# Third shared-expert unit moved ahead of the expert loop, expert pipeline deepened by one stage, loop trip counts loaded earlier

A Trainium2 kernel in raw Bass, reviewed for correctness before it was run.

## The reference

~~~python
import numpy as np
import jax
import jax.numpy as jnp
def _softmax(x, axis=-1):
    return jax.nn.softmax(x, axis=axis)
def _gelu(x):
    return jax.nn.gelu(x, approximate=True)
def _silu(x):
    return jax.nn.silu(x)
def _sigmoid(x):
    return jax.nn.sigmoid(x)
def _layernorm(x, axis=-1, eps=1e-05):
    m = jnp.mean(x, axis=axis, keepdims=True)
    v = jnp.var(x, axis=axis, keepdims=True)
    return (x - m) / jnp.sqrt(v + eps)
def _scatter_add(tgt, idx, src, axis=0):
    return tgt.at[idx].add(src)
def _segment_sum(src, seg, n):
    return jax.ops.segment_sum(src, seg, n)
kernel_name = 'mk_xattn_ffn_d1_seqx_r8_1d90e1'
def setup_inputs(seed: int=0):
    np.random.seed(seed)
    _w = jnp.asarray
    def _rec_inputs():
        import jax
        import jax.numpy as jnp
        _rk = jax.random.key(seed)
        x = 0.5 + 0.2887 * jax.random.normal(jax.random.fold_in(_rk, 1), (4, 256, 256), jnp.float32)
        _lenS = 256 - jax.random.randint(jax.random.fold_in(_rk, 7), (4,), 0, max(1, 256 // 4) + 1, jnp.int32)
        _lenS2 = 256 - jax.random.randint(jax.random.fold_in(_rk, 8), (4,), 0, max(1, 256 // 4) + 1, jnp.int32)
        _ctx_512P = jax.random.normal(jax.random.fold_in(_rk, 11), (4, 16, 64), jnp.float32)
        _ctx_512c = jax.random.dirichlet(jax.random.fold_in(_rk, 511), 0.3 * jnp.ones((16,), jnp.float32), (4, 256))
        _ctx_512t = jnp.einsum('bsk,bkd->bsd', _ctx_512c, _ctx_512P)
        _ctx_512t = _ctx_512t * jax.lax.rsqrt(jnp.mean(jnp.square(_ctx_512t)) + 1e-12) * 0.953939
        ctx_512 = 7.22013e-05 + 1.00017 * (_ctx_512t + 0.3 * jax.random.normal(jax.random.fold_in(_rk, 611), (4, 256, 64), jnp.float32))
        _validS = jnp.arange(256)[None, :] < _lenS[:, None]
        _validS2 = jnp.arange(256)[None, :] < _lenS2[:, None]
        _causal = jnp.tril(jnp.ones((256, 256), dtype=bool))
        mask_SxS2_bk1 = jnp.broadcast_to(_validS2[0:1, :], (256, 256))
        mask_BxS2_bf0 = jnp.logical_not(jnp.ones((4, 256), dtype=bool))
        return (x, ctx_512, mask_SxS2_bk1, mask_BxS2_bf0)
    x, ctx_512, mask_SxS2_bk1, mask_BxS2_bf0 = _rec_inputs()
    def _L0_xattn_setup():
        import jax, jax.numpy as jnp
        import numpy as np
        B, S, H = (8, 256, 64)
        key = jax.random.key(seed)
        kq, kk, kqc, kwq, kwk = jax.random.split(key, 5)
        q = jax.random.normal(kq, (B, S, H), dtype=jnp.float32)
        k = jax.random.normal(kk, (B, S, H), dtype=jnp.float32)
        qc_score = jax.random.uniform(kqc, (B, S, S), dtype=jnp.float32)
        attn_mask = jnp.triu(jnp.ones((S, S), dtype=bool), k=1)
        key_padding_mask = jnp.zeros((B, S), dtype=bool)
        scale = 1.0 / np.sqrt(H)
        Wq = jax.random.normal(kwq, (H, H), dtype=jnp.float32) * scale
        Wk = jax.random.normal(kwk, (H, H), dtype=jnp.float32) * scale
        bq = jnp.zeros((H,), dtype=jnp.float32)
        bk = jnp.zeros((H,), dtype=jnp.float32)
        return {'q': q, 'k': k, 'attn_mask': attn_mask, 'key_padding_mask': key_padding_mask, 'qc_score': qc_score, 'Wq': Wq, 'bq': bq, 'Wk': Wk, 'bk': bk}
    _L0_xattn_all = _L0_xattn_setup()
    _L0_xattn_in = {k: v for k, v in _L0_xattn_all.items() if k in ('Wq', 'bq', 'Wk', 'bk')}
    del _L0_xattn_all
    def _L0_ffn_setup():
        import jax, jax.numpy as jnp
        import numpy as np
        B, T, D, E, F, K, ND = (2, 32, 256, 64, 64, 4, 4)
        H = F * K
        N_SHARED = 2
        key = jax.random.key(seed)
        ks = jax.random.split(key, 12)
        s = lambda k, shape: jax.random.normal(k, shape, jnp.float32) * 0.02
        x = jax.random.normal(ks[0], (B, T, D), jnp.float32)
        Wr = s(ks[1], (E, D))
        router_bias = jnp.zeros((E,), jnp.float32)
        affinity = s(ks[2], (E, ND))
        te_W1 = s(ks[3], (D // 2, D))
        te_b1 = jnp.zeros((D // 2,), jnp.float32)
        te_W2 = s(ks[4], (ND, D // 2))
        te_b2 = jnp.zeros((ND,), jnp.float32)
        Wg = s(ks[5], (E, D, F))
        Wu = s(ks[6], (E, D, F))
        Wd = s(ks[7], (E, F, D))
        Sg = s(ks[8], (N_SHARED, D, H))
        Su = s(ks[9], (N_SHARED, D, H))
        Sd = s(ks[10], (N_SHARED, H, D))
        return dict(x=x, Wr=Wr, router_bias=router_bias, affinity=affinity, te_W1=te_W1, te_b1=te_b1, te_W2=te_W2, te_b2=te_b2, Wg=Wg, Wu=Wu, Wd=Wd, Sg=Sg, Su=Su, Sd=Sd)
    _L0_ffn_all = _L0_ffn_setup()
    _L0_ffn_in = {k: v for k, v in _L0_ffn_all.items() if k in ('Wr', 'router_bias', 'affinity', 'te_W1', 'te_b1', 'te_W2', 'te_b2', 'Wg', 'Wu', 'Wd', 'Sg', 'Su', 'Sd')}
    del _L0_ffn_all
    return {'x': x, 'ctx_512': ctx_512, 'mask_SxS2_bk1': mask_SxS2_bk1, 'mask_BxS2_bf0': mask_BxS2_bf0, 'L0_xattn_Wq': _L0_xattn_in['Wq'], 'L0_xattn_bq': _L0_xattn_in['bq'], 'L0_xattn_Wk': _L0_xattn_in['Wk'], 'L0_xattn_bk': _L0_xattn_in['bk'], 'L0_ffn_Wr': _L0_ffn_in['Wr'], 'L0_ffn_router_bias': _L0_ffn_in['router_bias'], 'L0_ffn_affinity': _L0_ffn_in['affinity'], 'L0_ffn_te_W1': _L0_ffn_in['te_W1'], 'L0_ffn_te_b1': _L0_ffn_in['te_b1'], 'L0_ffn_te_W2': _L0_ffn_in['te_W2'], 'L0_ffn_te_b2': _L0_ffn_in['te_b2'], 'L0_ffn_Wg': _L0_ffn_in['Wg'], 'L0_ffn_Wu': _L0_ffn_in['Wu'], 'L0_ffn_Wd': _L0_ffn_in['Wd'], 'L0_ffn_Sg': _L0_ffn_in['Sg'], 'L0_ffn_Su': _L0_ffn_in['Su'], 'L0_ffn_Sd': _L0_ffn_in['Sd']}
def reference(x, ctx_512, mask_SxS2_bk1, mask_BxS2_bf0, L0_xattn_Wq, L0_xattn_bq, L0_xattn_Wk, L0_xattn_bk, L0_ffn_Wr, L0_ffn_router_bias, L0_ffn_affinity, L0_ffn_te_W1, L0_ffn_te_b1, L0_ffn_te_W2, L0_ffn_te_b2, L0_ffn_Wg, L0_ffn_Wu, L0_ffn_Wd, L0_ffn_Sg, L0_ffn_Su, L0_ffn_Sd):
    import jax
    import jax.numpy as jnp
    def _L0_xattn_ref(q, k, attn_mask, key_padding_mask, qc_score, Wq, bq, Wk, bk):
        import jax, jax.numpy as jnp
        import numpy as np
        B, S, H = (8, 256, 64)
        qp = jnp.einsum('bsh,oh->bso', q, Wq) + bq
        kp = jnp.einsum('bth,oh->bto', k, Wk) + bk
        scaling = jnp.asarray(float(H) ** (-0.5), dtype=qp.dtype)
        scores = jnp.einsum('bsh,bth->bst', qp, kp) * scaling
        scores = scores * qc_score
        mask = attn_mask[None, :, :] | key_padding_mask[:, None, :]
        scores = jnp.where(mask, -jnp.inf, scores)
        return jax.nn.softmax(scores, axis=-1)
    def _L0_ffn_ref(x, Wr, router_bias, affinity, te_W1, te_b1, te_W2, te_b2, Wg, Wu, Wd, Sg, Su, Sd):
        import jax, jax.numpy as jnp
        import numpy as np
        B, T, D, E, F, K, ND = (2, 32, 256, 64, 64, 4, 4)
        H = F * K
        N_SHARED = 2
        b, t, d = x.shape
        n = b * t
        flat = x.reshape(n, d)
        xm = x.mean(axis=1)
        h1 = jax.nn.gelu(xm @ te_W1.T + te_b1, approximate=False)
        task_dist = jax.nn.softmax(h1 @ te_W2.T + te_b2, axis=-1)
        dom = task_dist @ affinity.T
        logits = (flat @ Wr.T).reshape(b, t, E) + 0.5 * dom[:, None, :]
        logits = logits.reshape(n, E)
        scores = jax.nn.softmax(logits, axis=-1)
        _, topk_idx = jax.lax.top_k(logits + router_bias, K)
        topk_scores = jnp.take_along_axis(scores, topk_idx, axis=-1)
        topk_scores = topk_scores / (topk_scores.sum(-1, keepdims=True) + 1e-08)
        combine = jnp.zeros((n, E), x.dtype).at[jnp.arange(n)[:, None], topk_idx].add(topk_scores)
        g = jnp.einsum('nd,edf->enf', flat, Wg)
        u = jnp.einsum('nd,edf->enf', flat, Wu)
        h = jax.nn.silu(g) * u
        hw = h * combine.T[:, :, None]
        out = jnp.einsum('enf,efd->nd', hw, Wd)
        for i in range(Sg.shape[0]):
            sh = jax.nn.silu(flat @ Sg[i]) * (flat @ Su[i])
            out = out + sh @ Sd[i]
        return out.reshape(b, t, d)
    x = x + _L0_xattn_ref(ctx_512, ctx_512, mask_SxS2_bk1, mask_BxS2_bf0, _layernorm(x, axis=-1), L0_xattn_Wq, L0_xattn_bq, L0_xattn_Wk, L0_xattn_bk)
    x = x + _L0_ffn_ref(_layernorm(x, axis=-1), L0_ffn_Wr, L0_ffn_router_bias, L0_ffn_affinity, L0_ffn_te_W1, L0_ffn_te_b1, L0_ffn_te_W2, L0_ffn_te_b2, L0_ffn_Wg, L0_ffn_Wu, L0_ffn_Wd, L0_ffn_Sg, L0_ffn_Su, L0_ffn_Sd)
    return x
_drawn_inputs = setup_inputs
def setup_inputs(seed=0):
    import zlib
    import numpy as np
    out = dict(_drawn_inputs(seed))
    spreads = {'L0_xattn_bq': (0.0, 0.8),
     'L0_xattn_bk': (0.0, 0.8),
     'L0_ffn_router_bias': (0.0, 0.8),
     'L0_ffn_te_b1': (0.0, 2.0),
     'L0_ffn_te_b2': (0.0, 2.0)}
    factors = {'L0_ffn_Wr': 7.691,
     'L0_ffn_affinity': 8.0,
     'L0_ffn_te_W1': 182.265,
     'L0_ffn_te_W2': 8.0,
     'L0_ffn_Wg': 7.189,
     'L0_ffn_Wu': 7.097,
     'L0_ffn_Wd': 7.109,
     'L0_ffn_Sg': 6.796,
     'L0_ffn_Su': 6.7,
     'L0_ffn_Sd': 6.72}
    for name, (base, spread) in spreads.items():
        noise = np.random.default_rng([zlib.crc32(name.encode()), seed]).standard_normal(out[name].shape)
        drawn = base * np.exp(spread * noise) if base else spread * noise
        out[name] = jnp.asarray(drawn.astype(out[name].dtype))
    for name, factor in factors.items():
        out[name] = (out[name] * factor).astype(out[name].dtype)
    return out
~~~

## The kernel before

This version passed the check below.

Parts that the change does not touch are left out, as marked.

~~~python
from contextlib import ExitStack
import concourse.bass as bass
from concourse import mybir
F32 = mybir.dt.float32
F16 = mybir.dt.float16
BF16 = mybir.dt.bfloat16
I32 = mybir.dt.int32
U32 = mybir.dt.uint32
U8 = mybir.dt.uint8
ALU = mybir.AluOpType
ACT = mybir.ActivationFunctionType
AX = mybir.AxisListType
P = 128
B, S, D = 4, 256, 256
H = 64
E, F, K, ND = 64, 64, 4, 4
NSH, HSH = 2, 256
N = B * S
NT = N // P
TPB = S // P
DC = D // P
HB = P // 2
NP = E // 2
OT = 16
MAXOV = 32
NG = 2 * MAXOV
ND2 = (NP + OT) // 2
SLOTS = (NP + MAXOV) * P
STEP = N
NJ = NT * K
GJ = 2 * K
BIG = 1e30
SENTINEL = -3e38
CHOSEN = 3e38
ROUND = 12582912.0
SKIP = 5001.0
EPS = 1e-5
XD = 3
XB = 2 * XD
YD = 3
GROUP_W = DC * 2 * F + D // 2
G0, G1 = 0, DC * 2 * F
LG_BANK = (4, 6)
NC = 8
EARLY = 2
NR = NJ // GJ
def build_xattn_moe(nc, x, proj, amask, kmask, router, task, b2, rbias, shared, w, out):
    z_dram = nc.dram_tensor("z_rows", (N, D), F32, kind="Internal").ap()
    y_dram = nc.dram_tensor("y_slots", (SLOTS, D), I32, kind="Internal").ap()
    with ExitStack() as ctx:
        def sb(name, shape, dt=F32):
            return ctx.enter_context(nc.sbuf_tensor(name, shape, dt))
        def sem(name):
            return ctx.enter_context(nc.semaphore(name))
        w_sb = sb("w_sb", [P, E, GROUP_W])
        wgu_v = w_sb[:, :, G0:G1].rearrange("p e (c n) -> p e c n", c=DC)
        shared_sb = sb("shared_sb", [P, NSH * 2 * DC * HSH + NSH * DC * D])
        sgu_sb = shared_sb[:, 0:NSH * 2 * DC * HSH].rearrange("p (i g c h) -> p i g c h", i=NSH, g=2, c=DC)
        sd_sb = shared_sb[:, NSH * 2 * DC * HSH:].rearrange("p (q d) -> p q d", d=D)
        proj_sb = sb("proj_sb", [P, N + 2 * H + 2])
# ... lines 61 to 76 left out
        qkT = sb("qkT", [P, 2, N])
        sgu_v = qkT[:, :, :].rearrange("p a (r n) -> p a r n", r=2)
        sc = sb("sc", [P, 2, TPB, S])
        kneg = z[:, 0:B, :].rearrange("p b t -> p (b t)")
        aneg = z[:, B:B + TPB, :]
        xg = sb("xg", [P, XB, D])
        xgT = sb("xgT", [P, 2, 2, DC, P])
        sg = sb("sg", [P, 2, 2, F])
        hh = sb("hh", [P, 2, 2, 2, F])
        hT = sb("hT", [P, 2, 2, P])
        ysb = sb("ysb", [P, YD, 2, D])
        tok_now = sb("tok_now", [P, 2], U32)
        ident = sb("ident", [P, P])
# ... lines 90 to 147 left out
        banks = ctx.enter_context(nc.psum_tensor("pb", [P, 8, 512], F32))
# ... lines 149 to 176 left out
        xT_ps, xT_sb, tok_set, gu_ps, silu_ok, h_ok, hT_ps, hT_sb, y_ps, y_sb = (
            sem("xT_ps"), sem("xT_sb"), sem("tok_set"), sem("gu_ps"), sem("silu_ok"), sem("h_ok"), sem("hT_ps"),
            sem("hT_sb"), sem("y_ps"), sem("y_sb"))
        zeroed = sem("zeroed")
        y_out = [sem(f"y_out{n}") for n in range(YD)]
        back = [sem(f"back{n}") for n in range(NC)]
        pick_ok, w_step = sem("pick_ok"), sem("w_step")
        down_ps, mixed, shared_in, out_ok = sem("down_ps"), sem("mixed"), sem("shared_in"), sem("out_ok")
        def x_rows(dram, b):
            return dram[b * S:(b + 1) * S, :].rearrange("(c p) d -> p c d", p=P)
        def turn_count(eng):
            eng.wait_ge(turns_step, 3)
            return eng.value_load(turns[0:1, 0:1], min_val=1, max_val=(MAXOV - OT) // 2)
        units = [(0, 0, 0), (0, 0, 1), (0, 1, 0), (1, 0, 0), (1, 1, 0), (0, 1, 1), (1, 0, 1), (1, 1, 1)]
        block = ctx.enter_context(nc.Block())
        @block.sync
        def _(sp):
            sp.dma_start(proj_sb[0:H, :], proj).then_inc(ld_proj, 16)
            sp.dma_start(xs[:, 0:TPB, :], x_rows(x, 0)).then_inc(ld_x[0], 16)
            sp.dma_start(kmask_sb[:, :], kmask.partition_broadcast(P)).then_inc(ld_kmask, 16)
            sp.dma_start(amask_sb[:, :, :], amask.rearrange("(c p) t -> p c t", p=P)).then_inc(ld_mask, 16)
            for b in range(1, B):
                sp.dma_start(xs[:, TPB * b:TPB * (b + 1), :], x_rows(x, b)).then_inc(ld_x[b], 16)
            sp.dma_start(router_sb[:, :], router).then_inc(ld_router, 16)
            sp.dma_start(aff_sb[:, :], task).then_inc(ld_task, 16)
            sp.dma_start(b2_sb[:, :], b2.partition_broadcast(B)).then_inc(ld_b2, 16)
            sp.dma_start(rb_sb[:, :], rbias.partition_broadcast(P)).then_inc(ld_rb, 16)
            sp.dma_start(shared_sb[:, :], shared).then_inc(ld_shared, 16)
            def load_weights(n):
                sp.dma_start(w_sb[:, 8 * n:8 * (n + 1), :], w[8 * n:8 * (n + 1), :, :].rearrange("e p n -> p e n")).then_inc(ld_w[n], 16)
            for n in range(4):
                load_weights(n)
            for b in range(B):
                sp.wait_ge(z_ok, TPB * (b + 1))
                sp.dma_start(x_rows(z_dram, b), z[:, TPB * b:TPB * (b + 1), :]).then_inc(z_out, 16)
                load_weights(4 + b)
            def store(at, ring):
                return sp.dma_start(y_dram[at, :].rearrange("(i p) d -> p i d", p=P), ysb[:, ring, :, :].bitcast(I32))
            def experts_of(place):
                _, vals = nc.values_load_multi_w_load_instructions(
                    group_e[0:1, place], engines=[mybir.EngineType.SP], min_val=0, max_val=E - 1,
                    skip_runtime_bounds_check_because="VectorE has bounded the expert of every group by E - 1")
                return list(vals)
            def reload(entry, expert):
                return sp.dma_start(w_sb[:, entry, :], w[bass.ds(expert, 1), :, :].rearrange("o p n -> p (o n)"))
            for d in range(ND2):
                sp.wait_ge(y_sb, d + 1)
                store(slice(2 * d * P, 2 * (d + 1) * P), d % YD).then_inc(y_out[d % YD], 16)
                if d == 0:
                    sp.wait_ge(at_ok, 2)
                if d < OT + 2 and d % 2 == 0:
                    pair = experts_of(slice(2 * d, 2 * d + 4))
                if d < OT + 2:
                    for h in range(2):
                        reload(2 * d + h, pair[2 * (d % 2) + h]).then_inc(ld_over[d // 2], 16)
            n_turns = turn_count(sp)
            with sp.Fori(0, n_turns) as turn:
                sp.wait_ge(y_sb, turn + (ND2 + 1))
                store(bass.ds(turn * (2 * P) + 2 * ND2 * P, 2 * P), ND2 % YD).then_inc(y_out[ND2 % YD], 16)
                later = experts_of(bass.ds(turn * 4 + (2 * OT + 4), 4))
                for h in range(4):
                    reload(2 * OT + h, later[h]).then_inc(ld_over[OT // 2], 16)
            sp.wait_ge(mixed, K)
            sp.wait_ge(ld_over[OT // 2], n_turns * 64 + 64)
            for i in range(NT):
                sp.wait_ge(mixed, (i + 1) * K)
                sp.wait_ge(shared_in, i + 1)
                sp.dma_start(out[i * P:(i + 1) * P, :], xs[:, i, :]).then_inc(out_ok, 16)
            sp.wait_ge(out_ok, 16 * NT)
        @block.gpsimd
        def _(pool):
# ... lines 248 to 254 left out
            g.iota(e_step[:, :], [[STEP, E]], base=0, channel_multiplier=0, allow_small_or_imprecise_dtypes=True).then_inc(step_ok, 1)
            pool.wait_ge(const_ok, 3)
            g.affine_select(out=ident[:, :], in_=ident[:, :], compare_op=ALU.not_equal, fill=1.0, base=0,
                            pattern=[[-1, P]], channel_multiplier=1).then_inc(const_ok, 1)
            g.affine_select(out=tri[:, :], in_=ones_bf[:, :], compare_op=ALU.is_ge, fill=0.0, base=0,
                            pattern=[[1, P]], channel_multiplier=-1).then_inc(const_ok, 1)
            g.memset(tri_less[:, :], float(HB)).then_inc(const_ok, 1)
            pool.wait_ge(const_ok, 8)
            g.affine_select(out=tri_less[:, :], in_=tri_less[:, :], compare_op=ALU.is_gt, fill=0.0, base=0,
                            pattern=[[1, E]], channel_multiplier=-1).then_inc(const_ok, 1)
            def add_masks(b):
                if b == 0:
                    pool.wait_ge(aneg_ok, 1)
                    pool.wait_ge(mask_ok, 1)
                g.tensor_tensor(mb[:, :, b, :], aneg, kneg[:, b * S:(b + 1) * S].unsqueeze(1).broadcast_to([P, TPB, S]),
                                ALU.add).then_inc(mask_ok, 1)
            for b in range(B):
                t = slice(TPB * b, TPB * (b + 1))
                pool.wait_ge(var1, b + 1)
                g.tensor_tensor(rstd1[:, t], veps[:, 0, t], mhalf[:, t], ALU.pow).then_inc(rstd1_ok, 1)
                if b >= 1:
# ... lines 276 to 279 left out
            for b in range(B):
                pool.wait_ge(var2, b + 1)
                t = slice(TPB * b, TPB * (b + 1))
                g.tensor_tensor(rstd2[:, t], veps[:, 1, t], mhalf[:, t], ALU.pow).then_inc(rstd2_ok, 1)
            pool.wait_ge(lmax_ok, 1)
            g.tensor_tensor(logit[:, :, :], logit[:, :, :], lmax[:, :].unsqueeze(2).broadcast_to([P, NT, E]),
                            ALU.subtract).then_inc(lsub_ok, 1)
            pool.wait_ge(z_out, 16 * B)
            pool.wait_ge(zeroed, 1)
            pool.wait_ge(tok_step, 3)
            for t in range(2 * ND2):
                n = t % XB
                if t >= XB:
                    pool.wait_ge(xT_ps, t // 2 - XD + 1)
                if t == NP:
                    pool.wait_ge(tok_step, 5)
                which = tok[:, t:t + 1] if t < NP else tok_over[:, t - NP:t - NP + 1]
                g.indirect_dma_start(xg[:, n, :], None, z_dram, bass.IndirectOffsetOnAxis(ap=which, axis=0),
                                     bounds_check=N - 1, oob_is_err=False).then_inc(got[n], 16)
            pool.wait_ge(xT_ps, ND2 - XD + 1)
            turn_no = ctx.enter_context(pool.register("turn_no"))
            pool.reg_mov(turn_no, 1)
            n_turns = turn_count(pool)
            with pool.Fori(0, n_turns) as _:
                pool.wait_ge(tok_set, turn_no)
                pool.reg_add(turn_no, turn_no, 1)
                for i in range(2):
                    n = 2 * (ND2 % XD) + i
                    g.indirect_dma_start(xg[:, n, :], None, z_dram, bass.IndirectOffsetOnAxis(ap=tok_now[:, i:i + 1], axis=0),
                                         bounds_check=N - 1, oob_is_err=False).then_inc(got[n], 16)
            for n in range(YD):
                more = n_turns * 16 if n == ND2 % YD else 0
                pool.wait_ge(y_out[n], more + 16 * ((ND2 - 1 - n) // YD + 1))
            last_row = n_turns * (2 * P) + (2 * ND2 * P - 1)
            pool.wait_ge(slotf, 5)
            for j in range(NJ):
                if j >= NC:
                    pool.wait_ge(mixed, j - NC + 1)
                g.indirect_dma_start(z[:, j % NC, :].bitcast(I32), None, y_dram,
                                     bass.IndirectOffsetOnAxis(ap=slot_i[:, 0, j:j + 1].bitcast(U32), axis=0),
                                     bounds_check=last_row, oob_is_err=False).then_inc(back[j % NC], 16)
        def evac_zT(act, b):
            act.wait_ge(zT_ps, b + 1)
            for c in range(DC):
                nc.scalar.activation(zT[:, c, b * S:(b + 1) * S], pb[b][:, c * S:(c + 1) * S], ACT.Identity,
                                     accum_out=zsum[:, c, b:b + 1]).then_inc(zT_sb, 1)
        @block.scalar
        def _(act):
            a = nc.scalar
            for blk in range(2):
                if blk == 1:
                    act.wait_ge(ld_mask, 16)
                    a.activation(aneg, amask_sb[:, :, :], ACT.Identity, scale=-BIG).then_inc(aneg_ok, 1)
                act.wait_ge(proj_ps, blk + 1)
                for w in range(2):
                    a.activation(qkT[0:H, w, blk * 512:(blk + 1) * 512], pb[blk][w * H:(w + 1) * H, :], ACT.Identity,
                                 bias=proj_sb[0:H, N + 2 * H + w:N + 2 * H + w + 1]).then_inc(qk_sb, 1)
            def centre(b):
                act.wait_ge(nmr1_ok, b + 1)
                for i in range(TPB * b, TPB * (b + 1)):
                    a.activation(qc[:, i, :], xs[:, i, :], ACT.Identity, bias=nmr1[:, i:i + 1], scale=rstd1[:, i:i + 1]).then_inc(qc_ok, 1)
            def normalise(b):
                act.wait_ge(nmr2_ok, b + 1)
                for c in range(TPB):
                    i = TPB * b + c
                    a.activation(z[:, i, :], xs[:, i, :], ACT.Identity, bias=nmr2[:, i:i + 1], scale=rstd2[:, i:i + 1]).then_inc(z_ok, 1)
            centre(0)
            centre(1)
# ... lines 348 to 366 left out
            act.wait_ge(task_dve, 3)
            a.activation(tl[:, 1, :], tl[:, 0, :], ACT.Exp, bias=ts_[:, 1:2], accum_out=ts_[:, 2:3]).then_inc(task_exp, 1)
            for half in range(2):
                act.wait_ge(lb_ok, 2 + half)
                a.activation(logit[:, 4 * half:4 * half + 4, :],
                             pb[LG_BANK[half]][:, 0:4 * E].rearrange("p (i e) -> p i e", e=E), ACT.Identity).then_inc(logit_sb, 1)
            act.wait_ge(lsub_ok, 1)
            a.activation(logit[:, :, :], logit[:, :, :], ACT.Exp).then_inc(lexp_ok, 1)
            def unit(n):
                act.wait_ge(unit_ps, n + 1)
                if n >= 2:
                    act.wait_ge(unit_h, n - 1)
                bank = 2 * (n % 2)
                a.activation(sgu_v[:, 0, n % 2, :], pb[bank][:, :], ACT.Silu).then_inc(unit_sb, 1)
                if n < EARLY:
                    a.activation(sgu_v[:, 1, n % 2, :], pb[bank + 1][:, :], ACT.Identity).then_inc(unit_sb, 1)
            def value(r, tiles, base):
                n = r % 2
                act.wait_ge(onehot, 2 * (base + r) + 1)
                if base + r >= 2:
                    act.wait_ge(listed, base + r - 1)
                for c in range(GJ // K):
                    i = r * GJ // K + c
                    a.activation(oh_val[:, n, 0:tiles, c * K:(c + 1) * K], oh_tile[:, n, 0:tiles, c * K:(c + 1) * K], ACT.Identity,
                                 scale=tok_no[:, i:i + 1]).then_inc(valued, 1)
            unit(0)
            for r in range(NR):
                value(r, NP, 0)
            for n in range(1, EARLY):
                unit(n)
            def gate(d, n):
                act.wait_ge(gu_ps, d + 1)
                a.activation(sg[:, n, :, :], pb[2 + n][:, 0:4 * F].rearrange("p (i f) -> p i f", i=2)[:, :, 0:F], ACT.Silu).then_inc(silu_ok, 1)
            def evac_hT(d, n):
                act.wait_ge(hT_ps, d + 1)
                a.activation(hT[:, n, :, :], pb[2 + n][:, 256:512].rearrange("p (i n) -> p i n", i=2), ACT.Identity).then_inc(hT_sb, 1)
            def evac_y(d, ring):
                act.wait_ge(y_ps, d + 1)
                for i in range(2):
                    ins = a.activation(ysb[:, ring, i, :].rearrange("p (h c) -> p h c", h=2), banks[:, 4:6, i * P:(i + 1) * P], ACT.Identity)
                ins.then_inc(y_sb, 1)
            for d in range(ND2):
                if d >= 2:
                    act.wait_ge(h_ok, d - 1)
                gate(d, d % 2)
                if d >= 1:
                    if d > YD:
                        act.wait_ge(y_out[(d - 1) % YD], 16 * ((d - 1) // YD))
                    evac_y(d - 1, (d - 1) % YD)
                if d >= 2:
                    act.wait_ge(y_ps, d - 1)
                evac_hT(d, d % 2)
                if d < NR:
                    value(d, MAXOV, NR)
            act.wait_ge(y_out[(ND2 - 1) % YD], 16 * ((ND2 - 1) // YD))
            evac_y(ND2 - 1, (ND2 - 1) % YD)
            n_turns = turn_count(act)
            with act.Fori(0, n_turns) as turn:
                d, n, ring = turn + ND2, ND2 % 2, ND2 % YD
                act.wait_ge(h_ok, d)
                gate(d, n)
                act.wait_ge(y_ps, d)
                evac_hT(d, n)
                act.wait_ge(y_out[ring], turn * 16 + 16 * (ND2 // YD))
                evac_y(d, ring)
            for n in range(EARLY, len(units)):
                unit(n)
        @block.vector
        def _(dve):
            v = nc.vector
            v.memset(xg[:, :, :], 0.0).then_inc(zeroed, 1)
            v.memset(group_e[:, :], 0).then_inc(at_ok, 1)
            v.memset(tok_over[:, MAXOV:], 0).then_inc(tok_step, 1)
            def stats(b):
                t = slice(TPB * b, TPB * (b + 1))
# ... lines 442 to 576 left out
            def tokens(dst, src, tiles, rounds, step):
                dve.wait_ge(listed, rounds)
                v.tensor_scalar(empty[:, 0:tiles], src, 0.0, SKIP, ALU.is_equal, ALU.mult).then_inc(tok_step, 1)
                dve.wait_ge(tok_step, step + 1)
                v.scalar_tensor_tensor(dst, src, -1.0, empty[:, 0:tiles], ALU.add, ALU.add).then_inc(tok_step, 1)
            def needs():
                dve.wait_ge(count_ps, 1)
# ... lines 584 to 646 left out
                pk = pick[:, :].rearrange("p (i k) -> p i k", k=K)
                v.tensor_reduce(zden[:, 1, :], pk, AX.X, ALU.add).then_inc(w_step, 1)
                dve.wait_ge(w_step, 2)
                v.scalar_tensor_tensor(zden[:, 2, :], zden[:, 0, :], 1e-8, zden[:, 1, :], ALU.mult, ALU.add).then_inc(w_step, 1)
                dve.wait_ge(w_step, 3)
                v.reciprocal(zden[:, 0, :], zden[:, 2, :]).then_inc(w_step, 1)
                dve.wait_ge(w_step, 4)
                v.tensor_tensor(wgt[:, :].rearrange("p (i k) -> p i k", k=K), pk,
                                zden[:, 0, :].unsqueeze(2).broadcast_to([P, NT, K]), ALU.mult).then_inc(w_step, 1)
            def unit(n):
                i, hc, blk = units[n]
                dve.wait_ge(unit_sb, 2 * n + 2 if n < EARLY else EARLY + n + 1)
                u = sgu_v[:, 1, n % 2, :] if n < EARLY else pb[2 * (n % 2) + 1][:, :]
                v.tensor_tensor(hsh[:, 2 * i + hc, blk * 512:(blk + 1) * 512], sgu_v[:, 0, n % 2, :], u,
                                ALU.mult).then_inc(unit_h, 1)
            for n in range(EARLY):
                unit(n)
            def evac_xT(d, n):
                dve.wait_ge(xT_ps, d + 1)
                v.tensor_copy(xgT[:, n, :, :, :].rearrange("p i c n -> p (i c n)"), pb[n][:, :]).then_inc(xT_sb, 1)
            def hidden(d, n):
                dve.wait_ge(silu_ok, d + 1)
                up = pb[2 + n][:, 0:4 * F].rearrange("p (i f) -> p i f", i=2)[:, :, F:2 * F]
                for k in range(2):
                    ins = v.tensor_tensor(hh[:, n, :, k, :], sg[:, n, :, :], up, ALU.mult)
                ins.then_inc(h_ok, 1)
            evac_xT(0, 0)
            evac_xT(1, 1)
            for d in range(ND2):
                if d >= 2:
                    dve.wait_ge(hT_ps, d - 1)
                hidden(d, d % 2)
                if d + 2 < ND2:
                    dve.wait_ge(gu_ps, d + 1)
                    evac_xT(d + 2, d % 2)
                if d == 0:
                    group_experts()
                if d < NR:
                    one_hot(d, MAXOV, lanes, NR, NP)
                if d == NR:
                    dve.wait_ge(lexp_ok, 1)
                    dve.wait_ge(z_out, 16 * B)
                    v.tensor_reduce(zden[:, 0, :], logit[:, :, :], AX.X, ALU.add).then_inc(w_step, 1)
                    tokens(tok_over[:, 0:MAXOV], pb[6][:, 192:192 + MAXOV], MAXOV, 2 * NR, 3)
                    dve.wait_ge(tok_step, 5)
                    v.tensor_copy(tok_now[:, :], tok_over[:, OT:OT + 2]).then_inc(tok_set, 1)
                if NR < d <= NR + NJ // 2:
                    pick_choice(2 * (d - NR - 1))
                    pick_choice(2 * (d - NR - 1) + 1)
                if d == NR + NJ // 2 + 1:
                    weights_of_choices()
            n_turns = turn_count(dve)
            with dve.Fori(0, n_turns) as turn:
                d, n = turn + ND2, ND2 % 2
                dve.wait_ge(gu_ps, d)
                evac_xT(d, n)
                v.tensor_copy(tok_now[:, :], tok_over[:, bass.ds(turn * 2 + (OT + 2), 2)]).then_inc(tok_set, 1)
                dve.wait_ge(hT_ps, d)
                hidden(d, n)
            def add_choice(j):
                i, k = j // K, j % K
                dve.wait_ge(back[j % NC], 16 * (j // NC + 1))
                if k:
                    dve.wait_ge(mixed, j)
# ... lines 711 to 714 left out
            def add_shared(i):
                dve.wait_ge(down_ps, i + 1)
                dve.wait_ge(mixed, min(K * (i + 1), NJ - 1))
                v.tensor_tensor(xs[:, i, :], pb[4 + i % 4][:, 0:D], xs[:, i, :], ALU.add).then_inc(shared_in, 1)
            unit(EARLY)
            unit(EARLY + 1)
            dve.wait_ge(w_step, 5)
            for i in range(NT):
                for j in range(i * K, (i + 1) * K):
                    if j == NJ - 1:
                        add_shared(NT - 3)
                        add_shared(NT - 2)
                        add_shared(NT - 1)
                    add_choice(j)
                if EARLY + 2 + i < len(units):
                    unit(EARLY + 2 + i)
                if 2 <= i < NT - 1:
                    add_shared(i - 2)
        @block.tensor
        def _(pe):
            t = nc.tensor
            pe.wait_ge(ld_proj, 16)
            for blk in range(2):
                t.matmul(pb[blk][:, :], proj_sb[0:H, N:N + 2 * H], proj_sb[0:H, blk * 512:(blk + 1) * 512],
                         start=True, stop=True).then_inc(proj_ps, 1)
            for b in range(B):
                pe.wait_ge(qk_sb, 2 * (b // 2 + 1))
                for c in range(TPB):
                    q0 = b * S + c * P
                    ins = t.matmul(pb[4 + b][:, c * S:(c + 1) * S], qkT[0:H, 0, q0:q0 + P], qkT[0:H, 1, b * S:(b + 1) * S],
                                   start=True, stop=True)
                ins.then_inc(score_ps, 1)
            pe.wait_ge(const_ok, 9)
            def logits(b):
                pe.wait_ge(zT_sb, DC * (b + 1))
                if b == 0:
                    pe.wait_ge(ld_router, 16)
                if b % 2 == 0:
                    pe.wait_ge(score_x, LG_BANK[b // 2] - 3)
                for c in range(TPB):
                    i = TPB * b + c
                    for h in range(DC):
                        t.matmul(pb[LG_BANK[b // 2]][:, i % 4 * E:(i % 4 + 1) * E], zT[:, h, i * P:(i + 1) * P], wr_sb[:, h, :],
                                 start=(i % 4 == 0 and h == 0), stop=False, skip_group_check=True)
            def unit(n, g, halves=(0, 1)):
                i, hc, blk = units[n]
                if n == 0 and g == 0 and 0 in halves:
                    pe.wait_ge(ld_shared, 16)
                if 2 <= n < EARLY + 2:
                    pe.wait_ge(unit_sb, 2 * (n - 1))
                elif n >= EARLY + 2:
                    pe.wait_ge(unit_h, n - 1)
                for h in halves:
                    ins = t.matmul(pb[2 * (n % 2) + g][:, :], sgu_sb[:, i, g, h, hc * P:(hc + 1) * P],
                                   zT[:, h, blk * 512:(blk + 1) * 512], start=(h == 0), stop=(h == DC - 1),
                                   skip_group_check=True)
                if g and 1 in halves:
                    ins.then_inc(unit_ps, 1)
            for b in range(B):
                pe.wait_ge(z_ok, TPB * (b + 1))
                for h in range(DC):
                    for c in range(TPB):
                        i = TPB * b + c
                        ins = t.transpose(pb[b][:, h * S + c * P:h * S + (c + 1) * P], z[:, i, h::DC], ident[:, :])
                ins.then_inc(zT_ps, 1)
                if b >= 1:
                    logits(b - 1)
            pe.wait_ge(zT_sb, DC * B)
            pe.wait_ge(score_x, B)
            for h in range(DC):
                ins = t.matmul(pb[5][:, 0:B], te1_sb[:, h, :], zsum[:, h, :], start=(h == 0), stop=(h == DC - 1))
            ins.then_inc(h1_ps, 1)
            pe.wait_ge(h1_ok, 1)
            t.matmul(pb[5][0:B, 16:16 + ND], h1[:, :], te2_sb, start=True, stop=True).then_inc(tl_ps, 1)
# ... lines 789 to 793 left out
            for b in range(B):
                ins = t.matmul(pb[LG_BANK[b // 2]][:, b % 2 * TPB * E:(b % 2 + 1) * TPB * E].rearrange("p (i e) -> p i e", e=E),
                               tdT[:, b:b + 1].broadcast_to([ND, P]), aff_sb[:, :].unsqueeze(1).broadcast_to([ND, TPB, E]),
                               start=False, stop=(b % 2 == 1), skip_group_check=True)
                if b % 2:
                    ins.then_inc(logit_ps, 1)
            unit(0, 0)
            pe.wait_ge(step_ok, 1)
            pe.wait_ge(score_x, B)
# ... lines 803 to 806 left out
            for i in range(NT - 1):
                ins = t.matmul(pb[7][:, (i + 1) * E:].rearrange("p (i e) -> p i e", e=E), ones_bf[:, :],
                               chosen[:, i, :].unsqueeze(1).broadcast_to([P, NT - 1 - i, E]),
                               start=False, stop=(i == NT - 2), skip_group_check=True)
            ins.then_inc(rank_ps, 1)
            pe.wait_ge(logit_sb, 2)
            for i in range(NT):
                ins = t.matmul(pb[5][0:E, 0:P], chosen[:, i, :], ones_bf[:, :], start=(i == 0), stop=(i == NT - 1))
            ins.then_inc(count_ps, 1)
            unit(0, 1)
            unit(1, 0)
            def list_tokens(r, tiles, base, col):
                pe.wait_ge(onehot, 2 * (base + r + 1))
                pe.wait_ge(valued, 2 * (base + r + 1))
                for j in range(GJ):
                    ins = t.matmul(pb[6][:, col:col + tiles], oh_lane[:, r % 2, :, j], oh_val[:, r % 2, 0:tiles, j],
                                   start=(r == 0 and j == 0), stop=(r == NR - 1 and j == GJ - 1), skip_group_check=True)
                ins.then_inc(listed, 1)
            for r in range(NR):
                list_tokens(r, NP, 0, 128)
# ... lines 827 to 832 left out
            t.matmul(pb[5][0:1, 260:261], need_bf[:, 0:1], ones_bf[0:E, 0:1], start=True, stop=True,
                     skip_group_check=True).then_inc(base_ps, 1)
            unit(1, 1)
            def split_x(d, n, ring):
                for i in range(2):
                    for h in range(DC):
                        ins = t.transpose(pb[n][:, (i * DC + h) * P:(i * DC + h + 1) * P], xg[:, 2 * ring + i, h::DC], ident[:, :])
                ins.then_inc(xT_ps, 1)
            def gate_up(d, n, entry):
                for i in range(2):
                    for c in range(DC):
                        for h in range(2):
                            own = slice(h * HB, (h + 1) * HB)
                            ins = t.matmul(pb[2 + n][own, i * 2 * F:(i + 1) * 2 * F], xgT[:, n, i, c, own], wgu_v[:, entry + 2 * i + h, c, :],
                                           start=(c == 0), stop=(c == DC - 1), skip_group_check=True)
                ins.then_inc(gu_ps, 1)
            def turn_h(d, n):
                for i in range(2):
                    ins = t.transpose(pb[2 + n][:, 256 + i * P:256 + (i + 1) * P], hh[:, n, i, :, :].rearrange("p k f -> p (k f)"), ident[:, :])
                ins.then_inc(hT_ps, 1)
            def down(d, n, entry):
                for i in range(2):
                    for h in range(2):
                        own = slice(h * HB, (h + 1) * HB)
                        for r in range(2):
                            rows = slice(r * HB, (r + 1) * HB)
                            ins = t.matmul(pb[4 + r][own, i * P:(i + 1) * P], hT[rows, n, i, own], w_sb[rows, entry + 2 * i + h, G1:],
                                           start=True, stop=True, skip_group_check=True)
                ins.then_inc(y_ps, 1)
            def entry_of(d):
                return 4 * d if d < NP // 2 else 4 * d - 2 * NP
            def x_here(d):
                for i in range(2):
                    pe.wait_ge(got[2 * (d % XD) + i], 16 * (d // XD + 1))
            pe.wait_ge(unit_sb, 2)
            x_here(0)
            split_x(0, 0, 0)
            x_here(1)
            split_x(1, 1, 1)
            pe.wait_ge(unit_sb, 2 * EARLY)
            for d in range(ND2):
                pe.wait_ge(xT_sb, d + 1)
                if d >= 2:
                    pe.wait_ge(hT_sb, d - 1)
                if d < NP // 2:
                    if d % 2 == 0:
                        pe.wait_ge(ld_w[d // 2], 16)
                else:
                    pe.wait_ge(ld_over[d - NP // 2], 64)
                gate_up(d, d % 2, entry_of(d))
                if d + 2 < ND2:
                    x_here(d + 2)
                    split_x(d + 2, d % 2, (d + 2) % XD)
                if d >= 1:
                    pe.wait_ge(hT_sb, d)
                    if d >= 2:
                        pe.wait_ge(y_sb, d - 1)
                    down(d - 1, (d - 1) % 2, entry_of(d - 1))
                pe.wait_ge(h_ok, d + 1)
                turn_h(d, d % 2)
                if d == 0:
                    pe.wait_ge(cmp_ok, 2)
                    pe.wait_ge(slot_ok, 1)
                    t.matmul(pb[7][0:1, 0:NG], ones_bf[0:E, 0:1], cmp[:, :], start=True, stop=True,
                             skip_group_check=True).then_inc(expert_ps, 1)
                if 1 <= d <= NR:
                    list_tokens(d - 1, MAXOV, NR, 192)
            pe.wait_ge(hT_sb, ND2)
            pe.wait_ge(y_sb, ND2 - 1)
            down(ND2 - 1, (ND2 - 1) % 2, entry_of(ND2 - 1))
            n_turns = turn_count(pe)
            with pe.Fori(0, n_turns) as turn:
                d, n = turn + ND2, ND2 % 2
                for i in range(2):
                    pe.wait_ge(got[2 * (ND2 % XD) + i], turn * 16 + 16 * (ND2 // XD + 1))
                pe.wait_ge(xT_sb, d)
                split_x(d, n, ND2 % XD)
                pe.wait_ge(ld_over[OT // 2], turn * 64 + 64)
                pe.wait_ge(hT_sb, d)
                pe.wait_ge(xT_sb, d + 1)
                gate_up(d, n, 2 * OT)
                pe.wait_ge(h_ok, d + 1)
                turn_h(d, n)
                pe.wait_ge(turns_step, 3)
                pe.wait_ge(hT_sb, d + 1)
                pe.wait_ge(y_sb, d)
                down(d, n, 2 * OT)
            end = n_turns + ND2
            pe.wait_ge(xT_sb, end)
            pe.wait_ge(hT_sb, end)
            def shared_out(i):
                if i >= 4:
                    pe.wait_ge(shared_in, i - 3)
                for q in range(NSH * DC):
                    ins = t.matmul(pb[4 + i % 4][:, 0:D], hsh[:, q, i * P:(i + 1) * P], sd_sb[:, q, :],
                                   start=(q == 0), stop=(q == NSH * DC - 1))
                ins.then_inc(down_ps, 1)
            for blk in range(2):
                for n in range(*((EARLY, 5), (5, len(units)))[blk]):
                    unit(n, 0)
                    unit(n, 1)
                pe.wait_ge(unit_h, (5, len(units))[blk])
                if blk == 0:
                    pe.wait_ge(y_sb, end)
                for i in range(blk * NT // 2, (blk + 1) * NT // 2):
                    shared_out(i)
def kernel(x, ctx_512, mask_SxS2_bk1, mask_BxS2_bf0, L0_xattn_Wq, L0_xattn_bq, L0_xattn_Wk, L0_xattn_bk,
# ... lines 940 to 965 left out
    aps = {k: nc.dram_tensor(f"in_{k}", v.shape, mybir.dt.from_np(v.dtype), kind="ExternalInput").ap() for k, v in arrays.items()}
    out = nc.dram_tensor("out", (N, D), F32, kind="ExternalOutput").ap()
# ... lines 968 to 971 left out
~~~

## The change

The change hides more latency around the expert loop. One more shared-expert unit runs before the loop, in PSUM banks 4 and 6, which are idle at that point. Inside the loop, the transpose of the hidden rows trails its gate/up matmuls by one step and the down projection trails by two, so TensorE need not wait for ScalarE and VectorE within a step. Each engine loads the dynamic trip count before its long loop (Pool inside it, after six gathers), so the load's latency does not fall between the static and the dynamic loop.

~~~diff
--- before.py
+++ after.py
@@ -41,9 +41,10 @@
 GROUP_W = DC * 2 * F + D // 2
 G0, G1 = 0, DC * 2 * F
 LG_BANK = (4, 6)
 NC = 8
-EARLY = 2
+EARLY = 3
+UNIT_BANKS = ((0, 1), (2, 3), (4, 6), (2, 3), (0, 1), (2, 3), (0, 1), (2, 3))
 NR = NJ // GJ
 def build_xattn_moe(nc, x, proj, amask, kmask, router, task, b2, rbias, shared, w, out):
     z_dram = nc.dram_tensor("z_rows", (N, D), F32, kind="Internal").ap()
     y_dram = nc.dram_tensor("y_slots", (SLOTS, D), I32, kind="Internal").ap()
@@ -218,8 +219,9 @@
                     skip_runtime_bounds_check_because="VectorE has bounded the expert of every group by E - 1")
                 return list(vals)
             def reload(entry, expert):
                 return sp.dma_start(w_sb[:, entry, :], w[bass.ds(expert, 1), :, :].rearrange("o p n -> p (o n)"))
+            n_turns = turn_count(sp)
             for d in range(ND2):
                 sp.wait_ge(y_sb, d + 1)
                 store(slice(2 * d * P, 2 * (d + 1) * P), d % YD).then_inc(y_out[d % YD], 16)
                 if d == 0:
@@ -228,9 +230,8 @@
                     pair = experts_of(slice(2 * d, 2 * d + 4))
                 if d < OT + 2:
                     for h in range(2):
                         reload(2 * d + h, pair[2 * (d % 2) + h]).then_inc(ld_over[d // 2], 16)
-            n_turns = turn_count(sp)
             with sp.Fori(0, n_turns) as turn:
                 sp.wait_ge(y_sb, turn + (ND2 + 1))
                 store(bass.ds(turn * (2 * P) + 2 * ND2 * P, 2 * P), ND2 % YD).then_inc(y_out[ND2 % YD], 16)
                 later = experts_of(bass.ds(turn * 4 + (2 * OT + 4), 4))
@@ -288,8 +289,10 @@
             pool.wait_ge(zeroed, 1)
             pool.wait_ge(tok_step, 3)
             for t in range(2 * ND2):
                 n = t % XB
+                if t == XB:
+                    n_turns = turn_count(pool)
                 if t >= XB:
                     pool.wait_ge(xT_ps, t // 2 - XD + 1)
                 if t == NP:
                     pool.wait_ge(tok_step, 5)
@@ -298,9 +301,8 @@
                                      bounds_check=N - 1, oob_is_err=False).then_inc(got[n], 16)
             pool.wait_ge(xT_ps, ND2 - XD + 1)
             turn_no = ctx.enter_context(pool.register("turn_no"))
             pool.reg_mov(turn_no, 1)
-            n_turns = turn_count(pool)
             with pool.Fori(0, n_turns) as _:
                 pool.wait_ge(tok_set, turn_no)
                 pool.reg_add(turn_no, turn_no, 1)
                 for i in range(2):
@@ -375,12 +377,12 @@
             def unit(n):
                 act.wait_ge(unit_ps, n + 1)
                 if n >= 2:
                     act.wait_ge(unit_h, n - 1)
-                bank = 2 * (n % 2)
-                a.activation(sgu_v[:, 0, n % 2, :], pb[bank][:, :], ACT.Silu).then_inc(unit_sb, 1)
+                gate_bank, up_bank = UNIT_BANKS[n]
+                a.activation(sgu_v[:, 0, n % 2, :], pb[gate_bank][:, :], ACT.Silu).then_inc(unit_sb, 1)
                 if n < EARLY:
-                    a.activation(sgu_v[:, 1, n % 2, :], pb[bank + 1][:, :], ACT.Identity).then_inc(unit_sb, 1)
+                    a.activation(sgu_v[:, 1, n % 2, :], pb[up_bank][:, :], ACT.Identity).then_inc(unit_sb, 1)
             def value(r, tiles, base):
                 n = r % 2
                 act.wait_ge(onehot, 2 * (base + r) + 1)
                 if base + r >= 2:
@@ -404,24 +406,30 @@
                 act.wait_ge(y_ps, d + 1)
                 for i in range(2):
                     ins = a.activation(ysb[:, ring, i, :].rearrange("p (h c) -> p h c", h=2), banks[:, 4:6, i * P:(i + 1) * P], ACT.Identity)
                 ins.then_inc(y_sb, 1)
+            def free_y(d):
+                if d >= YD:
+                    act.wait_ge(y_out[d % YD], 16 * (d // YD))
+            n_turns = turn_count(act)
             for d in range(ND2):
                 if d >= 2:
                     act.wait_ge(h_ok, d - 1)
                 gate(d, d % 2)
                 if d >= 1:
-                    if d > YD:
-                        act.wait_ge(y_out[(d - 1) % YD], 16 * ((d - 1) // YD))
-                    evac_y(d - 1, (d - 1) % YD)
+                    if d >= 3:
+                        act.wait_ge(y_ps, d - 2)
+                    evac_hT(d - 1, (d - 1) % 2)
                 if d >= 2:
-                    act.wait_ge(y_ps, d - 1)
-                evac_hT(d, d % 2)
+                    free_y(d - 2)
+                    evac_y(d - 2, (d - 2) % YD)
                 if d < NR:
                     value(d, MAXOV, NR)
-            act.wait_ge(y_out[(ND2 - 1) % YD], 16 * ((ND2 - 1) // YD))
-            evac_y(ND2 - 1, (ND2 - 1) % YD)
-            n_turns = turn_count(act)
+            act.wait_ge(y_ps, ND2 - 2)
+            evac_hT(ND2 - 1, (ND2 - 1) % 2)
+            for d in range(ND2 - 2, ND2):
+                free_y(d)
+                evac_y(d, d % YD)
             with act.Fori(0, n_turns) as turn:
                 d, n, ring = turn + ND2, ND2 % 2, ND2 % YD
                 act.wait_ge(h_ok, d)
                 gate(d, n)
@@ -655,12 +663,13 @@
                                 zden[:, 0, :].unsqueeze(2).broadcast_to([P, NT, K]), ALU.mult).then_inc(w_step, 1)
             def unit(n):
                 i, hc, blk = units[n]
                 dve.wait_ge(unit_sb, 2 * n + 2 if n < EARLY else EARLY + n + 1)
-                u = sgu_v[:, 1, n % 2, :] if n < EARLY else pb[2 * (n % 2) + 1][:, :]
+                u = sgu_v[:, 1, n % 2, :] if n < EARLY else pb[UNIT_BANKS[n][1]][:, :]
                 v.tensor_tensor(hsh[:, 2 * i + hc, blk * 512:(blk + 1) * 512], sgu_v[:, 0, n % 2, :], u,
                                 ALU.mult).then_inc(unit_h, 1)
-            for n in range(EARLY):
+            n_turns = turn_count(dve)
+            for n in range(EARLY - 1):
                 unit(n)
             def evac_xT(d, n):
                 dve.wait_ge(xT_ps, d + 1)
                 v.tensor_copy(xgT[:, n, :, :, :].rearrange("p i c n -> p (i c n)"), pb[n][:, :]).then_inc(xT_sb, 1)
@@ -670,8 +679,9 @@
                 for k in range(2):
                     ins = v.tensor_tensor(hh[:, n, :, k, :], sg[:, n, :, :], up, ALU.mult)
                 ins.then_inc(h_ok, 1)
             evac_xT(0, 0)
+            unit(EARLY - 1)
             evac_xT(1, 1)
             for d in range(ND2):
                 if d >= 2:
                     dve.wait_ge(hT_ps, d - 1)
@@ -694,9 +704,8 @@
                     pick_choice(2 * (d - NR - 1))
                     pick_choice(2 * (d - NR - 1) + 1)
                 if d == NR + NJ // 2 + 1:
                     weights_of_choices()
-            n_turns = turn_count(dve)
             with dve.Fori(0, n_turns) as turn:
                 d, n = turn + ND2, ND2 % 2
                 dve.wait_ge(gu_ps, d)
                 evac_xT(d, n)
@@ -725,10 +734,10 @@
                         add_shared(NT - 3)
                         add_shared(NT - 2)
                         add_shared(NT - 1)
                     add_choice(j)
-                if EARLY + 2 + i < len(units):
-                    unit(EARLY + 2 + i)
+                if 1 <= i and EARLY + 1 + i < len(units):
+                    unit(EARLY + 1 + i)
                 if 2 <= i < NT - 1:
                     add_shared(i - 2)
         @block.tensor
         def _(pe):
@@ -759,14 +768,12 @@
             def unit(n, g, halves=(0, 1)):
                 i, hc, blk = units[n]
                 if n == 0 and g == 0 and 0 in halves:
                     pe.wait_ge(ld_shared, 16)
-                if 2 <= n < EARLY + 2:
-                    pe.wait_ge(unit_sb, 2 * (n - 1))
-                elif n >= EARLY + 2:
+                if n >= EARLY + 2:
                     pe.wait_ge(unit_h, n - 1)
                 for h in halves:
-                    ins = t.matmul(pb[2 * (n % 2) + g][:, :], sgu_sb[:, i, g, h, hc * P:(hc + 1) * P],
+                    ins = t.matmul(pb[UNIT_BANKS[n][g]][:, :], sgu_sb[:, i, g, h, hc * P:(hc + 1) * P],
                                    zT[:, h, blk * 512:(blk + 1) * 512], start=(h == 0), stop=(h == DC - 1),
                                    skip_group_check=True)
                 if g and 1 in halves:
                     ins.then_inc(unit_ps, 1)
@@ -863,14 +870,18 @@
                 return 4 * d if d < NP // 2 else 4 * d - 2 * NP
             def x_here(d):
                 for i in range(2):
                     pe.wait_ge(got[2 * (d % XD) + i], 16 * (d // XD + 1))
-            pe.wait_ge(unit_sb, 2)
+            pe.wait_ge(tok_step, 3)
+            unit(2, 0)
+            unit(2, 1)
+            n_turns = turn_count(pe)
+            pe.wait_ge(unit_sb, 4)
             x_here(0)
             split_x(0, 0, 0)
             x_here(1)
             split_x(1, 1, 1)
-            pe.wait_ge(unit_sb, 2 * EARLY)
+            pe.wait_ge(unit_h, EARLY)
             for d in range(ND2):
                 pe.wait_ge(xT_sb, d + 1)
                 if d >= 2:
                     pe.wait_ge(hT_sb, d - 1)
@@ -879,29 +890,32 @@
                         pe.wait_ge(ld_w[d // 2], 16)
                 else:
                     pe.wait_ge(ld_over[d - NP // 2], 64)
                 gate_up(d, d % 2, entry_of(d))
+                if d >= 1:
+                    pe.wait_ge(h_ok, d)
+                    turn_h(d - 1, (d - 1) % 2)
                 if d + 2 < ND2:
                     x_here(d + 2)
                     split_x(d + 2, d % 2, (d + 2) % XD)
-                if d >= 1:
-                    pe.wait_ge(hT_sb, d)
-                    if d >= 2:
-                        pe.wait_ge(y_sb, d - 1)
-                    down(d - 1, (d - 1) % 2, entry_of(d - 1))
-                pe.wait_ge(h_ok, d + 1)
-                turn_h(d, d % 2)
+                if d >= 2:
+                    pe.wait_ge(hT_sb, d - 1)
+                    if d >= 3:
+                        pe.wait_ge(y_sb, d - 2)
+                    down(d - 2, d % 2, entry_of(d - 2))
                 if d == 0:
                     pe.wait_ge(cmp_ok, 2)
                     pe.wait_ge(slot_ok, 1)
                     t.matmul(pb[7][0:1, 0:NG], ones_bf[0:E, 0:1], cmp[:, :], start=True, stop=True,
                              skip_group_check=True).then_inc(expert_ps, 1)
                 if 1 <= d <= NR:
                     list_tokens(d - 1, MAXOV, NR, 192)
-            pe.wait_ge(hT_sb, ND2)
-            pe.wait_ge(y_sb, ND2 - 1)
-            down(ND2 - 1, (ND2 - 1) % 2, entry_of(ND2 - 1))
-            n_turns = turn_count(pe)
+            pe.wait_ge(h_ok, ND2)
+            turn_h(ND2 - 1, (ND2 - 1) % 2)
+            for d in range(ND2 - 2, ND2):
+                pe.wait_ge(hT_sb, d + 1)
+                pe.wait_ge(y_sb, d)
+                down(d, d % 2, entry_of(d))
             with pe.Fori(0, n_turns) as turn:
                 d, n = turn + ND2, ND2 % 2
                 for i in range(2):
                     pe.wait_ge(got[2 * (ND2 % XD) + i], turn * 16 + 16 * (ND2 // XD + 1))
~~~

## The check

The check is the build for the chip, then a run in the instruction-level simulator with its race detector on. The run must end, and the outputs must be finite and agree with the reference within bounds. The ways it can end:

A. it passes
B. a data race: two accesses to the same memory (SBUF, PSUM or DRAM) that nothing orders, a PSUM bank conflict among them
C. a semaphore race: a wait that different increments can meet, or an increment or clear that is not ordered with a wait and can change what the wait sees
D. deadlock or hang: instructions wait on each other for ever, whether the build finds the cycle, the simulator stops, or the run times out
E. NaN or inf turns up in an output or on the way
F. wrong values: finite, but they differ from the reference by more than the check allows
G. a read of memory that was never written or still holds another tile's data, or an access out of bounds
H. the build refuses the kernel: no space, an operand or instruction that the hardware rules do not allow, or a check of the builder such as low-precision accumulation
I. the chip stops the program with an error

## The review, before the run

**Banks 4 and 6 for unit 2.** Both held logits. ScalarE's copies out raise `logit_sb`, and TensorE already passed `pe.wait_ge(logit_sb, 2)`. Bank 6 also holds the token list in columns 128:160. Its readers are the two operations of `tokens`, which take `tok_step` from 1 to 3, and the new `pe.wait_ge(tok_step, 3)` covers both.

A late VectorE reader of logits is unlikely. ScalarE waits for `lsub_ok` before `value`, and `tokens` needs `listed`, which needs `valued`. The row maximum is therefore taken before `tok_step` reaches 3.

Afterwards `pe.wait_ge(unit_h, EARLY)` means unit 2 has left both banks. Only then can `down(0)` write bank 4 or `list_tokens(0, MAXOV, NR, 192)` restart bank 6.

**Unit counts.** `unit_sb` is 6 after three early units, and unit 3 makes it 7 = `EARLY + n + 1`. The `sgu_v` slot of unit 2 is guarded by `unit_h` ≥ 1.

TensorE's units 3 and 4 now have no wait of their own. They write banks (2,3) and (0,1), freed by `hT_sb` and `xT_sb` ≥ `end`. Units 5, 6 and 7 wait for `unit_h` 4, 5 and 6, the earlier users of their banks.

VectorE runs 0, 1, 2, then 3 and 4, then 5, 6, 7 at i = 1, 2, 3, so none is missed. Units 0, 2, 3 and 4 fill block 0 before `shared_out(0)`.

**Loop start.** TensorE issues unit 2, loads the count, splits x(0) and x(1), then waits for `unit_h` 3. VectorE runs `evac_xT(0)`, unit 2, `evac_xT(1)`. ScalarE finishes unit 2 before `gate(0)`. There is no cycle. Pool issues its first six gathers before `turn_count(pool)`, which covers `x_here(2)`.

**Steady state, step d.**
- `gate_up(d)` waits for `hT_sb` ≥ d−1, so bank 2+d%2 has been emptied of d−2.
- `turn_h(d-1)` waits for `h_ok` ≥ d, so `gate` and `hidden` have finished reading that bank.
- `down(d-2)` waits for `hT_sb` ≥ d−1 and `y_sb` ≥ d−2, so banks 4 and 5 are empty.
- `evac_hT(d-1)` waits for `y_ps` ≥ d−2, so `down(d-3)`, same parity of `hT`, is done.
- `hidden(d)` waits for `hT_ps` ≥ d−1, which TensorE gives in step d−1.
- `evac_y(d-2)` waits for `y_ps` ≥ d−1, given in TensorE's step d. That step needs from ScalarE only step d−1.

For d = 0, `group_experts` needs `expert_ps`, which TensorE now issues without `turn_h(0)`. For d = 1 to 4, `list_tokens(d-1)` needs step d−1 of ScalarE and VectorE. No cycle appears.

**Tail.** `turn_h(23)` needs `h_ok` 24. `evac_hT(23)` needs `y_ps` 22, given in step 23. `down(22)` needs `hT_sb` 23 and `y_sb` 22; `down(23)` needs 24 and 23. All counters reach 24 before the dynamic loop, as its waits on `turn + ND2` expect.

**Weights and stores.** Reload d writes entries 2d and 2d+1 once `y_sb` ≥ d+1. Their user in the first pass is step d//2, finished by then. Step 23 needs `ld_over[7]`, issued after `evac_y(15)` in ScalarE's step 17. `free_y(d)` waits for 16·(d//3), so one store per ring slot is in flight.

**PSUM written bits.** No accumulation group stays open across another start in its bank and 32-partition quadrants. The overflow list in bank 6 starts after unit 2 and shares the bank with nothing until `tokens` reads it.

**Least trusted place.** The early `turn_count` calls wait for `turns_step` 3, and the code that raises it is not shown. If it were inside `group_experts`, VectorE would wait on itself. The total at `pb[5][0:1, 260:261]` is finished before `unit(1, 1)`, which suggests the count is ready before the units. A hidden alias of `hsh` is a smaller doubt.

Numerics, dtypes and shapes are unchanged.

Chances: A 77%, B 6%, C 2%, D 8%, E 1%, F 2%, G 1%, H 2%, I 1%.

Forecast: A

## The result

The version passed the check. It also gave the right result on a Trainium2 chip.

## An earlier try

An earlier version of this change failed with a data race:

~~~text
PsumBankConflict: PSUM bank conflict (core 0): PE WRITE(pb) and the earlier DVE READ(pb) both use PSUM bank 6, partitions 0-31, and nothing orders them: the earlier instruction is DVE instruction #148 and engine PE is only synchronized with DVE instructions through #147. Two engines may not access one 2048-byte PSUM bank within the same 32-partition quadrant at the same time, reads included and whether or not their bytes overlap (here partitions 0-127 on DVE and 0-127 on PE): the bank is one single-ported RAM per partition and the hardware does not arbitrate. On trn2 the NEFF runs to completion and NRT reports TRAINIUM_NC_ERROR_TYPE_PSUM_COLLISION (NRT_EXEC_COMPLETED_WITH_ERR, code 1004), a colliding read can return corrupted data and a colliding Activation or DVE write is mostly dropped; measured for every pairing of a PE write, an Activation read or write and a DVE read or write in one block, clean across quadrants and across banks. Order the two with a semaphore wait, or put them on different banks. (neuron-cc's scheduler fences such pairs, in a pass concourse does not run; Tile serializes the accesses to each PSUM bank.)
[cut]
~~~

From that version to this one:

~~~diff
--- before.py
+++ after.py
@@ -865,19 +865,19 @@
                             rows = slice(r * HB, (r + 1) * HB)
                             ins = t.matmul(pb[4 + r][own, i * P:(i + 1) * P], hT[rows, n, i, own], w_sb[rows, entry + 2 * i + h, G1:],
                                            start=True, stop=True, skip_group_check=True)
                 ins.then_inc(y_ps, 1)
             def entry_of(d):
                 return 4 * d if d < NP // 2 else 4 * d - 2 * NP
             def x_here(d):
                 for i in range(2):
                     pe.wait_ge(got[2 * (d % XD) + i], 16 * (d // XD + 1))
-            pe.wait_ge(tok_step, 2)
+            pe.wait_ge(tok_step, 3)
             unit(2, 0)
             unit(2, 1)
             n_turns = turn_count(pe)
             pe.wait_ge(unit_sb, 4)
             x_here(0)
             split_x(0, 0, 0)
             x_here(1)
             split_x(1, 1, 1)
             pe.wait_ge(unit_h, EARLY)
~~~

## Which parts matter

Each of these was run through the same check:

- the change without its part at lines 883 to 903 (from `if d + 2 < ND2:`) of the kernel before: passed the check

## Why

The version passed in the simulator and gave the right result on a Trainium2 chip.

**Bank 6, the place an earlier try decides.** The new early unit 2 writes banks 4 and 6, and bank 6 also holds the first token list. `tokens` reads its `src` twice. The `tensor_scalar` makes `empty`, and the `scalar_tensor_tensor` reads `src` again to make the token numbers. Each raises `tok_step`.

The memset of `tok_over` raises `tok_step` to 1, so the two reads take it to 2 and 3. The first call is in lines left out, but the second call's `step` of 3 and Pool's `pool.wait_ge(tok_step, 3)` fit this count.

With `pe.wait_ge(tok_step, 2)` only the first read was ordered before unit 2's matmuls. The tool reported a DVE read of bank 6 one instruction past what PE was synchronized with (#148 against #147). With 3 the second read is covered too, and that one number is the whole difference between the two versions. The two accesses conflict whatever columns they use, since the Trainium skill (PSUM — Partial Sum Buffer) guards by bank and quadrant, not by address.

**The other end of banks 4 and 6.** `pe.wait_ge(unit_h, EARLY)` stands before the expert loop. VectorE's third `unit_h` needs `unit_sb` 6, so ScalarE has read both banks by then. With a value of 2 the order would rest on ScalarE's program order: `valued` and `hT_sb`, which the first overflow `list_tokens` and `down(0)` wait for, are raised by ScalarE after unit 2's copies out. Whether that value would fail was not run.

**Later units.** Units 3 and 4 lost their own wait. They use banks (2, 3) and (0, 1), which `pe.wait_ge(hT_sb, end)` and `pe.wait_ge(xT_sb, end)` free. Units 5, 6 and 7 wait for `unit_h` 4, 5 and 6, which are units 3, 4 and 5, exactly the last users of their banks. Another order in `UNIT_BANKS` could need other wait values.

**The loop order.** ScalarE now does `gate(d)`, `evac_hT(d - 1)`, `evac_y(d - 2)`. The run without TensorE's part from `if d + 2 < ND2:` also passed, so this ScalarE order works with either TensorE order.

With the old TensorE order, step d waits for `hT_sb` d and `y_sb` d−1. ScalarE gives both in its step d, after `gate(d)`, and its `evac_y(d - 2)` needs only the `down(d - 2)` of TensorE's step d−1. With the new order, step d waits for `hT_sb` d−1 and `y_sb` d−2, which ScalarE gives one step earlier.

In both orders `hT` is reused safely. `evac_hT(d - 1)` waits for `y_ps` d−2, so `down(d - 3)`, the earlier user of that slot, is done. Both orders leave the pipeline's step counters (`gu_ps`, `h_ok`, `hT_ps`, `hT_sb`, `y_ps`, `y_sb`) at 24 for the dynamic loop, which waits on values built from `turn + ND2`.

**Early trip counts.** Each engine waits for `turns_step` 3. The pass shows that this value is reached without the work now behind the wait. On Pool the load stands at `t == XB`, after six gathers, so the first three pairs do not depend on it.

**Not settled.** The only run with a part left out concerns TensorE's loop order. The need for each remaining wait is by reading, and the writers of `turns_step` and the first `tokens` call are in lines left out.

## On a chip

This version also gave the right result on a Trainium2 chip, so correctness there is shown for that run. The Trainium skill (PSUM — Partial Sum Buffer) says a bank collision is not arbitrated and can return wrong data, so freedom from collisions rests on the waits and the race detector more than on one good chip run. Whether the deeper pipeline saves time is shown by nothing here.

## The review in hindsight

The forecast was right. The deciding step was: "Its readers are the two operations of `tokens`, which take `tok_step` from 1 to 3, and the new `pe.wait_ge(tok_step, 3)` covers both." It counted increments per read instead of accepting any wait on `tok_step`, and the earlier try failed with exactly the value one lower.

The step-by-step account of the loop also held. The run without TensorE's reordering adds that ScalarE's new order does not depend on it, which the review did not consider.

One real weakness is the phrase "A late VectorE reader of logits is unlikely." It is partly a likelihood where an ordering was needed; the chain through `lsub_ok`, `listed` and `valued` that follows argues it, but the code that takes the maximum is left out. The place named as least trusted, the early `turn_count` calls, proved sound. The wait value on bank 6 was the more fragile spot, as the earlier try shows.

## What to carry to other kernels

When work moves into a PSUM bank that was idle "by then", list every earlier reader and writer of that whole bank and count which semaphore value the last of them on each engine raises. A helper that reads its source twice and raises the semaphore after each read needs the second value; one less leaves the second read unordered, which here was a bank conflict. When a pipeline is deepened, check each engine's new order against the others' waits step by step and compare the counter totals at the hand-over to the next loop.
